# A change to a kernel

A Trainium2 kernel in Tile for eight cores. Each change is traced through the code before it is run; then its result is given, and at the end why.

## The inputs

From the reference program:

~~~python
kernel_name = 'mk_adj_preln_d4_adj_r2_ac5eaf'
~~~

The reference program's inputs, by name, type and shape, before any split over the cores:

~~~text
x: bfloat16 [128, 128, 128]
adj: bfloat16 [128, 128]
L0_gnn_Wg0: bfloat16 [128, 128]
L0_gnn_bg0: bfloat16 [128]
L0_gnn_Wg1: bfloat16 [128, 128]
L0_gnn_bg1: bfloat16 [128]
L0_gnn_Wih: bfloat16 [4, 512, 128]
L0_gnn_Whh: bfloat16 [4, 512, 128]
L0_gnn_bih: bfloat16 [4, 512]
L0_gnn_bhh: bfloat16 [4, 512]
L1_gnn_W1: bfloat16 [128, 128]
L1_gnn_b1: bfloat16 [128]
L1_gnn_W2: bfloat16 [128, 128]
L1_gnn_b2: bfloat16 [128]
L2_gnn_W1: bfloat16 [256, 128]
L2_gnn_b1: bfloat16 [256]
L2_gnn_g1: bfloat16 [256]
L2_gnn_be1: bfloat16 [256]
L2_gnn_W2: bfloat16 [128, 256]
L2_gnn_b2: bfloat16 [128]
L2_gnn_g2: bfloat16 [128]
L2_gnn_be2: bfloat16 [128]
L3_gnn_W1: bfloat16 [128, 256]
L3_gnn_W2: bfloat16 [256, 512]
L3_gnn_W3: bfloat16 [512, 128]
~~~

## The kernel

This version passes the check below. Parts that the changes do not touch are left out, as marked.

~~~python
import numpy as np
from concourse import mybir
F32=mybir.dt.float32; BF16=mybir.dt.bfloat16; I32=mybir.dt.int32
A=mybir.AluOpType; AF=mybir.ActivationFunctionType; AX=mybir.AxisListType
N=128
SC=4.0
F=64
J=16
LAG=2
SHAPES={"cols":([N,64],F32),"lam":([N,F],F32),"SG":([N,64],F32),"e":([N,N+1],F32),"IE":([N,2,N],F32),"BM":([N,2,N],F32),
    "PH":([N,16,2,18],F32),"ST":([N,2,8,2],F32),"Ncf":([N,F],F32),"Nc":([N,F+1],BF16),"iotab":([N,N],BF16),
    "Xn":([N,64],F32),"RS":([N,64],F32),"half":([N,8],F32),
    "lf_W0":([1,2,16],F32),"lf_W1":([1,2,16],F32),"lf_TH":([1,2,16],F32),"lf_FL":([1,1],F32)}
class Eig:
    def __init__(s, tc, pool, psum, adj):
        nc=s.nc=tc.nc; s.tc=tc; s.pool=pool; s.psum=psum
        s.held={}
        def T(n,sh=[N,N],d=F32):
            if n in s.held: return s.held[n]
            t=s.pool.tile(sh,d,name=n)
            return t
        s.T=T
        s.I=T("I"); s.shift=T("shift"); s.iota=T("iota"); s.pts=T("pts",[N,F])
        s.adjb=T("adjb",[N,N],BF16)
        nc.sync.dma_start(s.adjb[:],adj[:,:])
        pl=nc.gpsimd; v=nc.vector
        s.fz=T("fz",[N,512],BF16); v.memset(s.fz[:],0.0)
        rel=T("rel"); fl=dict(allow_small_or_imprecise_dtypes=True)
        pl.iota(rel[:],[[1,N]],base=0,channel_multiplier=-1,**fl)
        v.tensor_scalar(s.I[:],rel[:],0.0,None,A.is_equal)
        s.Ib=T("Ib",[N,N],BF16); v.tensor_scalar(s.Ib[:],rel[:],0.0,None,A.is_equal)
        pl.iota(s.pts[:],[[1,F]],base=0,channel_multiplier=F,**fl)
        pl.iota(s.iota[:],[[1,N]],base=0,channel_multiplier=0,**fl)
        s.pix=T("pix",[N,2]); pl.iota(s.pix[:],[[0,2]],base=0,channel_multiplier=1,**fl)
        v.tensor_scalar(s.shift[:],rel[:],1.0,None,A.is_equal)
    def filler(s,n):
        ft=s.P('fil')
        for a in n: s.mm(ft[:,0:a],s.Ib[:],s.fz[:,0:a])
    def hold(s,names):
        for n in names:
            sh,d=SHAPES.get(n,([N,N],F32)); s.held[n]=s.pool.tile(sh,d,name=n)
    def P(s,tag,n=N):
        return s.psum.tile([N,512],F32,name=tag,tag=tag)
    def mm(s,out,l,r,start=True,stop=True): s.nc.tensor.matmul(out,l,r,start=start,stop=stop)
    def bc(s,ap): return ap.broadcast_to([N,N])
    def setup(s):
        nc=s.nc; v=nc.vector; T=s.T
        s.a=T("a"); v.tensor_copy(s.a[:],s.adjb[:])
        s.filler([512]*9)
        pt=s.P("psA"); nc.tensor.transpose(pt[:,0:N],s.a[:],s.I[:])
        s.filler([512]*5)
        s.at=T("at"); v.tensor_copy(s.at[:],pt[:,0:N])
        c=s.c=T("cols",[N,64]); v.memset(c[:],0.0)
        v.reduce_sum(c[:,0:1],s.a[:],axis=AX.X); v.reduce_sum(c[:,1:2],s.at[:],axis=AX.X)
        jk=s.jk=T("jk")
        v.scalar_tensor_tensor(jk[:],s.a[:],1.0,s.I[:],A.mult,A.mult,accum_out=c[:,2:3])
        deg=c[:,3:4]
        v.tensor_tensor(deg,c[:,0:1],c[:,1:2],A.add); v.tensor_tensor(deg,deg,c[:,2:3],A.subtract)
        v.tensor_scalar(c[:,4:5],deg,1e-30,None,A.max)
        nc.scalar.activation(c[:,5:6],c[:,4:5],AF.Sqrt)
        v.reciprocal(c[:,6:7],c[:,5:6])
        v.tensor_tensor(c[:,9:10],c[:,6:7],c[:,6:7],A.mult); v.tensor_scalar(c[:,9:10],c[:,9:10],c[:,4:5],-0.5,A.mult,A.mult)
        v.scalar_tensor_tensor(c[:,6:7],c[:,9:10],1.5,c[:,6:7],A.add,A.mult)
        v.tensor_scalar(c[:,7:8],deg,0.0,None,A.is_gt)
        di=c[:,8:9]; v.tensor_tensor(di,c[:,6:7],c[:,7:8],A.mult)
        ps=s.P("psB"); s.mm(ps[:,0:N],s.bc(di),s.I[:])
        t=T("As");
        v.tensor_tensor(t[:],s.a[:],s.at[:],A.add)
        v.tensor_scalar(jk[:],s.I[:],deg,2.0,A.mult,A.mult)
        v.tensor_tensor(t[:],jk[:],t[:],A.subtract)
        v.tensor_scalar(t[:],t[:],di,0.5*SC,A.mult,A.mult)
        v.tensor_tensor(t[:],t[:],ps[:,0:N],A.mult)
        v.scalar_tensor_tensor(t[:],s.I[:],-SC,t[:],A.mult,A.add)
        s.As=t
        v.tensor_reduce(c[:,10:11],t[:],AX.X,A.add,apply_absolute_value=True)
        v.scalar_tensor_tensor(jk[:],t[:],1.0,s.I[:],A.mult,A.mult,accum_out=c[:,11:12])
        v.tensor_reduce(c[:,12:13],c[:,11:12],AX.X,A.add,apply_absolute_value=True)
        v.tensor_tensor(c[:,12:13],c[:,10:11],c[:,12:13],A.subtract)
        v.tensor_tensor(c[:,13:14],c[:,11:12],c[:,12:13],A.add)
        v.tensor_tensor(c[:,14:15],c[:,11:12],c[:,12:13],A.subtract)
        ps=s.P("psC"); s.mm(ps[:,0:N],s.bc(c[:,13:14]),s.I[:]); s.mm(ps[:,N:2*N],s.bc(c[:,14:15]),s.I[:])
        v.tensor_reduce(c[:,15:16],ps[:,0:N],AX.X,A.max)
        v.tensor_reduce(c[:,16:17],ps[:,N:2*N],AX.X,A.min)
        v.tensor_tensor(c[:,17:18],c[:,15:16],c[:,16:17],A.subtract)
        v.tensor_scalar(c[:,18:19],c[:,17:18],1.002/(N*F),None,A.mult)
        s.h=c[:,18:19]
        v.tensor_scalar(c[:,19:20],c[:,17:18],-0.001,None,A.mult)
        v.tensor_tensor(c[:,20:21],c[:,16:17],c[:,19:20],A.add); s.lo=c[:,20:21]
        s.lam=T("lam",[N,F]); v.tensor_scalar(s.lam[:],s.pts[:],s.h,s.lo,A.mult,A.add)
    def lanczos(s, steps=N, sturm=True, fill=None, burst=8, hook=None):
        nc=s.nc; v=nc.vector; T=s.T; tc=s.tc; ac=nc.scalar
        X=s.X=T("X"); R=s.R=T("R"); N2=s.N2=T("N2"); gam=s.gam=T("gam"); e2=s.e2=T("e2"); s.ne2=T("ne2")
        W2=128 if sturm else 1
        fill=((),(),(),(512,384),(256,)) if sturm else (((384,),(384,),(128,),(512,512,512)) if hook else ((256,),(256,),(256,),(512,384)))
        BT=T("BT"); sm=T("lsm",[N,16]); jk=T("ljk")
        v.tensor_copy(X[:,0:1],s.I[:,0:1]); v.tensor_copy(BT[:],s.As[:])
        Ib=s.Ib
        v.memset(e2[:,0:1],0.0)
        fz=s.fz
        ft=s.P('fil')
        def filler(n):
            for a in n: s.mm(ft[:,0:a],Ib[:],fz[:,0:a])
        if sturm:
            p=[T("pst%d"%i,[N,F]) for i in range(3)]
            sgn=[T("sgn%d"%i,[N,9*F],BF16) for i in range(2)]
            nc.gpsimd.memset(sgn[0][:,0:F],1.0)
            nc.gpsimd.memset(p[2][:],0.0); nc.gpsimd.memset(p[0][:],1.0)
            psc=T("psc",[N,F]); psc2=T("psc2",[N,F])
            v1=[T("v1%d"%i,[N,F]) for i in range(2)]; us=[T("u%d"%i,[N,F]) for i in range(2)]; prod=T("prod",[N,8*F],BF16)
            cnt=s.P("x5"); s.cntps=cnt
        def st_u(k):
            pk=p[k%3]
            if k%32==0 and k>0:
                pm=p[(k+2)%3]
                v.tensor_tensor(pm[:],pm[:],psc2[:],A.mult)
                v.tensor_tensor(pk[:],pk[:],psc2[:],A.mult)
            v.scalar_tensor_tensor(us[k%2][:],s.lam[:],gam[:,k:k+1],pk[:],A.subtract,A.mult)
            if k>0: ac.activation(v1[k%2][:],p[(k+2)%3][:],AF.Copy,scale=e2[:,k:k+1])
        def st_p(k):
            pk=p[k%3]; pn=p[(k+1)%3]; u=us[k%2]
            if k>0: STADD.tensor_tensor(pn[:],u[:],v1[k%2][:],A.subtract)
            else: v.tensor_copy(pn[:],u[:])
            ch=k//8; sl=k%8; sg=sgn[ch%2]; so=sgn[(ch+1)%2]
            ac.activation(sg[:,(sl+1)*F:(sl+2)*F],pn[:],AF.Sign)
            if sl==7:
                if k<N-1: ac.activation(so[:,0:F],pn[:],AF.Sign)
            m=k%32
            if m==28: v.scalar_tensor_tensor(psc[:],pn[:],-1.0,pn[:],A.mult,A.max)
            elif m==29: v.scalar_tensor_tensor(psc[:],pn[:],-1.0,psc[:],A.mult,A.max)
            elif m==30:
                v.tensor_tensor(psc[:],psc[:],pk[:],A.max)
                v.tensor_scalar(psc2[:].bitcast(I32),psc[:].bitcast(I32),0x7F800000,0x7F800000,A.bitwise_and,A.bitwise_xor)
        def st_c(k):
            ch=k//8; sg=sgn[ch%2]
            (v if ch==15 else nc.gpsimd).tensor_tensor(prod[:],sg[:,0:8*F],sg[:,F:9*F],A.mult)
        def st_m(k):
            ch=k//8
            for j in range(8): s.mm(cnt[:,0:F],Ib[:],prod[:,j*F:(j+1)*F],start=(ch==0 and j==0),stop=(ch==15 and j==7))
        STADD=v
        with tc.manual_schedule(engines={mybir.EngineType.PE,mybir.EngineType.DVE}):
          for k in range(steps):
            x=X[:,k:k+1]; r=R[:,k:k+1]; n2=N2[:,k:k+1]; resc=k%8==7; o=8*(k%2)
            xr=sm[:,o:o+1]; yr=sm[:,o+2:o+3]; y=sm[:,o+3:o+4]
            pa=s.P("psA"); s.mm(pa[:,0:1],s.As[:],x)
            xs=x
            if resc: xs=sm[:,o+4:o+5]; v.tensor_tensor(xs,x,R[:,k-1:k],A.mult)
            if k==0: filler([512]*burst)
            filler(fill[0])
            pn=s.P("n0"); s.mm(pn[:,0:1],s.bc(x),x.broadcast_to([N,1]))
            if k<N-1:
                filler(fill[1])
                pw=s.P("psC"); s.mm(pw[:,0:W2],BT[:],xs.broadcast_to([N,W2]))
            v.tensor_copy(y,pa[:,0:1])
            if hook: hook.pe(k)
            filler(fill[2])
            pd=s.P("psD"); s.mm(pd[:,0:1],s.bc(x),y)
            pb=s.P("psB"); nc.tensor.transpose(pb[:,0:N],x.broadcast_to([N,N]),s.I[:])
            if sturm and k>LAG and (k-LAG)%32 in (28,29,30,31,0): filler(fill[4])
            if sturm and k>=7+LAG+6 and (k-LAG-6)%8==7: st_m(k-LAG-6); filler(fill[3][1:])
            else: filler(fill[3])
            if sturm and k>=LAG: st_u(k-LAG)
            v.reciprocal(r,pn[:,0:1])
            v.tensor_scalar(xr,xs,r,-1.0,A.mult,A.mult)
            ac.copy(n2,pn[:,0:1])
            if hook: hook.a(k)
            v.tensor_scalar(yr,y,r,-1.0,A.mult,A.mult)
            if k<N-1:
                xn=X[:,k+1:k+2]
                v.scalar_tensor_tensor(xn,xr,pd[:,0:1],pw[:,0:1],A.mult,A.add)
                v.scalar_tensor_tensor(BT[:],pb[:,0:N],yr,BT[:],A.mult,A.add)
            ac.activation(gam[:,k:k+1],pd[:,0:1],AF.Copy,scale=r)
            if k>0: nc.gpsimd.tensor_tensor(e2[:,k:k+1],n2,R[:,k-1:k],A.mult)
            if k>0 and k%8==0:
                for _ in range(2): nc.gpsimd.tensor_tensor(e2[:,k:k+1],e2[:,k:k+1],N2[:,k-2:k-1],A.mult)
            if sturm and k>=LAG: st_p(k-LAG)
            if hook: hook.b(k)
            if sturm and k>=7+LAG and (k-LAG)%8==7: st_c(k-LAG)
          if sturm:
            s.neg(steps)
            for j in range(LAG,0,-1):
                st_u(steps-j); st_p(steps-j)
            s.vprep1()
            st_c(steps-1); st_m(steps-1)
            s.vprep()
          else:
            if hook: hook.pe(steps); hook.a(steps); hook.b(steps)
            s.neg(steps)
    def neg(s,steps): s.nc.vector.tensor_scalar(s.ne2[:,0:steps],s.e2[:,0:steps],-1.0,None,A.mult)
    def counts(s):
        s.nc.vector.tensor_copy(s.T("Ncf",[N,F])[:],s.cntps[:,0:F])
    def bprep(s):
        nc=s.nc; v=nc.vector; T=s.T
        s.Nc=T("Nc",[N,F+1],BF16); v.tensor_copy(s.Nc[:,F:F+1],s.pix[:,0:1])
        s.iotab=T("iotab",[N,N],BF16); nc.gpsimd.tensor_copy(s.iotab[:],s.iota[:])
    def bins(s):
        nc=s.nc; v=nc.vector; T=s.T; c=s.c
        nf=T("Ncf",[N,F])
        v.tensor_scalar(s.Nc[:,0:F],nf[:],0.5,64.0,A.mult,A.add)
        last=c[:,22:23]; v.tensor_scalar(last,nf[:,F-1:F],0.5,64.0,A.mult,A.add)
        ps=s.P("psA"); s.mm(ps[:,0:1],s.shift[:],last)
        G2=T("bG2",[N,N],BF16); v.tensor_scalar(G2[:],s.iotab[:],last,None,A.is_lt)
        H=T("bH",[N,N],BF16)
        v.scalar_tensor_tensor(H[:],s.iotab[:],ps[:,0:1],G2[:],A.is_ge,A.mult)
        ps=s.P("psB"); s.mm(ps[:,0:F+1],H[:],s.Nc[:])
        tmp=T("tmpF",[N,F])
        v.tensor_scalar(tmp[:],ps[:,0:F],s.pix[:,0:1],0.0,A.is_le,A.add,accum_out=c[:,31:32])
        v.tensor_scalar(c[:,37:38],ps[:,F:F+1],float(F),c[:,31:32],A.mult,A.add)
        v.tensor_scalar(c[:,37:38],c[:,37:38],-0.5,s.h,A.add,A.mult)
        s.l0=c[:,23:24]; v.tensor_tensor(s.l0,c[:,37:38],s.lo,A.add)
    def vprep1(s):
        nc=s.nc; v=nc.vector; T=s.T
        e=s.e=T("e",[N,N+1]); v.memset(e[:,0:1],1.0); v.memset(e[:,N:N+1],1.0)
        nc.scalar.activation(e[:,1:N],s.ne2[:,1:N],AF.Sqrt,scale=-1.0)
        ie=T("ie",[N,N+1]); v.reciprocal(ie[:],e[:])
        s.ie=ie
    def vprep(s):
        nc=s.nc; v=nc.vector; T=s.T; e=s.e; ie=s.ie
        s.IE=T("IE",[N,2,N]); s.BM=T("BM",[N,2,N])
        nc.gpsimd.tensor_copy(s.IE[:,0,:],ie[:,1:N+1]); nc.gpsimd.tensor_copy(s.IE[:,1,::-1],ie[:,0:N])
        v.tensor_tensor(s.BM[:,0,:],e[:,0:N],ie[:,1:N+1],A.mult); v.memset(s.BM[:,0,0:1],0.0)
        v.tensor_tensor(s.BM[:,1,::-1],e[:,1:N+1],ie[:,0:N],A.mult); v.memset(s.BM[:,1,0:1],0.0)
        S=s.S=8; L=s.L=16
        s.PH=T("PH",[N,2*S,2,L+2]); nc.gpsimd.memset(s.PH[:,:,:,0:2],0.0)
        nc.gpsimd.memset(s.PH[:,:,0,1:2],1.0); nc.gpsimd.memset(s.PH[:,:,1,0:1],1.0)
        s.ST=T("ST",[N,2,S,2]); nc.gpsimd.memset(s.ST[:],0.0); nc.gpsimd.memset(s.ST[:,:,0,0:1],1.0)
    def vecs(s):
        nc=s.nc; v=nc.vector; T=s.T; c=s.c; S=s.S; L=s.L; PH=s.PH; ST=s.ST; e=s.e
        D=T("D"); v.tensor_scalar(D[:],s.gam[:],s.l0,-1.0,A.subtract,A.mult)
        C=T("C",[N,2,N])
        v.tensor_tensor(C[:,0,:],D[:],s.IE[:,0,:],A.mult); v.tensor_tensor(C[:,1,:],D[:,::-1],s.IE[:,1,:],A.mult)
        Cv=C[:].rearrange("p d (s l) -> p (d s) l",l=L); Bv=s.BM[:].rearrange("p d (s l) -> p (d s) l",l=L)
        bc2=lambda ap: ap.unsqueeze(2).broadcast_to([N,2*S,2])
        t1=T("vt1",[N,2*S,2]); t2=[T("vt2%d"%i,[N,2*S,2]) for i in range(2)]
        for i in range(L):
            v.tensor_tensor(t2[i%2][:],bc2(Bv[:,:,i]),PH[:,:,:,i],A.mult)
            v.tensor_tensor(t1[:],bc2(Cv[:,:,i]),PH[:,:,:,i+1],A.mult)
            v.tensor_tensor(PH[:,:,:,i+2],t1[:],t2[i%2][:],A.subtract)
        M=T("vM",[N,2*S,2,2]); mx=T("vmx",[N,2*S]);
        v.tensor_reduce(mx[:],PH[:,:,:,L:L+2],AX.XY,A.max,apply_absolute_value=True)
        v.reciprocal(mx[:],mx[:])
        v.tensor_tensor(M[:],PH[:,:,:,L+1:L-1:-1],mx[:].unsqueeze(2).unsqueeze(3).broadcast_to([N,2*S,2,2]),A.mult)
        Mv=M[:].rearrange("p (d s) b c -> p d s b c",d=2)
        u1=T("vu1",[N,2,2]); u2=T("vu2",[N,2,2])
        for k in range(S-1):
            v.tensor_tensor(u1[:],Mv[:,:,k,0,:],ST[:,:,k,0:1].broadcast_to([N,2,2]),A.mult)
            v.tensor_tensor(u2[:],Mv[:,:,k,1,:],ST[:,:,k,1:2].broadcast_to([N,2,2]),A.mult)
            v.tensor_tensor(ST[:,:,k+1,:],u1[:],u2[:],A.add)
        STv=ST[:].rearrange("p d s c -> p (d s) c")
        w1=T("vw1",[N,2*S,L+1]); w2=T("vw2",[N,2*S,L+1])
        v.tensor_tensor(w1[:],PH[:,:,0,1:],STv[:,:,0:1].broadcast_to([N,2*S,L+1]),A.mult)
        nc.gpsimd.tensor_tensor(w2[:],PH[:,:,1,1:],STv[:,:,1:2].broadcast_to([N,2*S,L+1]),A.mult)
        v.tensor_tensor(w1[:],w1[:],w2[:],A.add)
        R=T("vR",[N,2,N]); Rv=R[:].rearrange("p d (s l) -> p (d s) l",l=L)
        v.reciprocal(Rv,w1[:,:,1:])
        v.tensor_tensor(Rv,w1[:,:,0:L],Rv,A.mult)
        v.memset(R[:,:,N-1:N],0.0)
        wf=s.P("x5")
        for i in range(10): s.mm(wf[:,0:N],s.I[:],R[:,i%2,:])
        g=T("g"); g2=T("g2")
        v.tensor_tensor(g[:,0:N-1],e[:,1:N],R[:,1,N-2::-1],A.mult); v.memset(g[:,N-1:N],0.0)
        v.tensor_tensor(g2[:,1:N],e[:,1:N],R[:,0,0:N-1],A.mult)
        v.tensor_tensor(g[:],D[:],g[:],A.subtract)
        v.tensor_tensor(g[:,1:N],g[:,1:N],g2[:,1:N],A.subtract)
        ga=T("ga"); v.scalar_tensor_tensor(ga[:],g[:],-1.0,g[:],A.mult,A.max)
        v.tensor_reduce(c[:,24:25],ga[:],AX.X,A.min)
        oh=g2; v.tensor_scalar(oh[:],ga[:],c[:,24:25],None,A.is_equal)
        zf=T("zf"); zb=T("zb")
        v.tensor_tensor_scan(zf[:],R[:,1,::-1],oh[:],0.0,A.mult,A.add)
        v.tensor_tensor_scan(zb[:,::-1],R[:,0,::-1],oh[:,::-1],0.0,A.mult,A.add)
        z=s.z=T("z"); v.tensor_tensor(z[:],zf[:],zb[:],A.add); v.tensor_tensor(z[:],z[:],oh[:],A.subtract)
        v.scalar_tensor_tensor(ga[:],z[:],1.0,z[:],A.mult,A.mult,accum_out=c[:,25:26])
        v.scalar_tensor_tensor(g[:],g[:],1.0,oh[:],A.mult,A.mult,accum_out=c[:,32:33])
        nc.scalar.activation(c[:,26:27],c[:,25:26],AF.Sqrt); v.reciprocal(c[:,27:28],c[:,26:27])
        v.tensor_scalar(z[:],z[:],c[:,27:28],None,A.mult)
        s.lamz=c[:,35:36]
        v.tensor_tensor(c[:,34:35],c[:,27:28],c[:,27:28],A.mult); v.tensor_tensor(c[:,34:35],c[:,34:35],c[:,32:33],A.mult)
        v.tensor_tensor(s.lamz,s.l0,c[:,34:35],A.subtract)
        ps=s.P("psD"); s.mm(ps[:,0:N],s.bc(s.l0),s.I[:])
        s.lmx=T("lmx",[N,1]); v.tensor_reduce(s.lmx[:],ps[:,0:N],AX.X,A.max)
        xt=s.P("psA"); nc.tensor.transpose(xt[:,0:N],s.X[:],s.I[:])
        QT=s.QT=T("QT"); v.tensor_copy(QT[:],xt[:,0:N])
        v.scalar_tensor_tensor(g[:],QT[:],1.0,QT[:],A.mult,A.mult,accum_out=c[:,28:29])
        nc.scalar.activation(c[:,29:30],c[:,28:29],AF.Sqrt); v.reciprocal(c[:,30:31],c[:,29:30])
        v.tensor_scalar(QT[:],QT[:],c[:,30:31],None,A.mult)
        pz=s.P("psB"); nc.tensor.transpose(pz[:,0:N],z[:],s.I[:])
        sel=T("sel",[N,4])
        for i,cc in enumerate((64,32,16)): nc.gpsimd.tensor_tensor(sel[:,i:i+1],s.I[:,cc-1:cc],s.I[:,cc:cc+1],A.add)
        nc.gpsimd.tensor_copy(sel[:,3:4],s.I[:,0:1])
        ps=s.P("x5"); s.mm(ps[:,0:4],QT[:],sel[:])
        qc=s.qc=T("qc",[N,4]); v.tensor_copy(qc[:],ps[:,0:4])
        ZT=T("ZT"); v.tensor_copy(ZT[:],pz[:,0:N])
        pu=s.P("psC"); pt=s.P("psD"); s.mm(pu[:,0:N],QT[:],ZT[:]); s.mm(pt[:,0:N],ZT[:],QT[:])
        s.U=T("U"); s.UT=T("UT"); nc.scalar.copy(s.U[:],pu[:,0:N]); nc.scalar.copy(s.UT[:],pt[:,0:N])
        s.gaps(s.lamz,0)
    def gaps(s,lam,it):
        nc=s.nc; v=nc.vector
        LR=s.LR=s.T("LR%d"%it); W=s.W=s.T("Wg%d"%it)
        pc=s.P("fil"); s.mm(pc[:,0:N],s.bc(lam),s.I[:])
        nc.scalar.copy(LR[:],pc[:,0:N])
        v.scalar_tensor_tensor(W[:],LR[:],lam,s.I[:],A.subtract,A.add)
        v.reciprocal(W[:],W[:])
        nc.gpsimd.tensor_tensor(W[:],W[:],s.I[:],A.subtract)
    def refine(s,it):
        nc=s.nc; v=nc.vector; c=s.c; ac=nc.scalar
        if it==0: s.rt=[s.T("rt%d"%i) for i in range(5)]
        AX_,GL,D,E,jk=s.rt; W=s.W; LR=s.LR
        pa=s.P("psA"); s.mm(pa[:,0:N],s.As[:],s.U[:]); pg=s.P("psB"); s.mm(pg[:,0:N],s.U[:],s.U[:])
        ac.copy(AX_[:],pa[:,0:N])
        v.tensor_tensor(GL[:],pg[:,0:N],LR[:],A.mult)
        pb=s.P("psC"); s.mm(pb[:,0:N],s.U[:],AX_[:])
        wf=s.P("x5")
        for i in range(3): s.mm(wf[:,0:N],s.I[:],GL[:])
        v.scalar_tensor_tensor(jk[:],pg[:,0:N],1.0,s.I[:],A.mult,A.mult,accum_out=c[:,33:34])
        v.tensor_scalar(c[:,36:37],c[:,33:34],-0.5,1.5,A.mult,A.add)
        ac.activation(D[:],s.I[:],AF.Copy,scale=c[:,36:37])
        v.tensor_tensor(E[:],pb[:,0:N],GL[:],A.subtract)
        v.tensor_tensor(E[:],E[:],W[:],A.mult)
        v.tensor_scalar(E[:],E[:],0.5,-0.5,A.min,A.max)
        v.tensor_tensor(E[:],E[:],D[:],A.add)
        pu=s.P("psA"); pt=s.P("psD"); s.mm(pu[:,0:N],s.UT[:],E[:]); s.mm(pt[:,0:N],E[:],s.UT[:])
        if it==0:
            v.scalar_tensor_tensor(jk[:],pb[:,0:N],1.0,s.I[:],A.mult,A.mult,accum_out=c[:,32:33])
            v.reciprocal(c[:,34:35],c[:,33:34]); v.tensor_tensor(c[:,38:39],c[:,32:33],c[:,34:35],A.mult)
        ac.copy(s.U[:],pu[:,0:N]); ac.copy(s.UT[:],pt[:,0:N])
        if it==0: s.gaps(c[:,38:39],1)
    def raw(s,pack):
        nc=s.nc; v=nc.vector; c=s.c; T=s.T
        qc=s.qc
        w=T("sw",[N,16])
        v.tensor_scalar(w[:,1:2],s.lmx[:],SC,None,A.add)
        v.tensor_tensor(w[:,2:3],w[:,1:2],w[:,1:2],A.mult)
        ps=s.P("psB"); s.mm(ps[:,0:4],s.U[:],qc[:])
        sv=T("sv",[N,4]); v.tensor_copy(sv[:],ps[:,0:4])
        sq=T("sq",[N,4]); v.tensor_tensor(sq[:],sv[:],sv[:],A.mult)
        m=T("smk",[N,4])
        for i,cc in ((0,64),(1,32),(2,16)):
            v.tensor_scalar(w[:,4+i:5+i],sq[:,i:i+1],s.ne2[:,cc:cc+1],-1.0/1.136e-13,A.mult,A.mult)
        v.tensor_scalar(m[:,0:3],w[:,4:7],w[:,2:3],None,A.is_gt); v.memset(m[:,3:4],1.0)
        v.tensor_scalar(w[:,8:11],m[:,0:3],-1.0,1.0,A.mult,A.add)
        v.tensor_tensor(w[:,11:12],w[:,8:9],w[:,9:10],A.mult)
        v.tensor_tensor(w[:,12:13],w[:,11:12],w[:,10:11],A.mult)
        v.tensor_tensor(m[:,1:2],m[:,1:2],w[:,8:9],A.mult)
        v.tensor_tensor(m[:,2:3],m[:,2:3],w[:,11:12],A.mult)
        v.tensor_copy(m[:,3:4],w[:,12:13])
        v.tensor_scalar(sq[:,0:3],sv[:,0:3],0.0,-2.0,A.is_ge,A.mult)
        v.tensor_scalar(sq[:,0:3],sq[:,0:3],1.0,None,A.add)
        v.tensor_scalar(sq[:,3:4],sv[:,3:4],0.0,2.0,A.is_ge,A.mult)
        v.tensor_scalar(sq[:,3:4],sq[:,3:4],-1.0,None,A.add)
        v.tensor_tensor(pack[:,N:N+4],sq[:],m[:],A.mult)
        v.tensor_copy(pack[:,0:N],s.UT[:])
class Tracker:
    def __init__(s,e):
        s.e=e; nc=s.nc=e.nc; v=nc.vector; T=e.T
        s.G=T("G"); s.Xn=T("Xn",[N,64]); s.RS=T("RS",[N,64]); s.trk=T("trk",[N,16*8]); s.half=T("half",[N,1])
        v.tensor_copy(s.G[:],e.I[:]); v.memset(e.SG[:],0.0); v.memset(s.half[:],0.5); v.memset(e.SG[:,0:1],1.0); v.memset(s.trk[:,0:1],-2e-6)
    def pe(s,k):
        k-=1
        if k<1: return
        s.pg=s.e.P("x5"); s.e.mm(s.pg[:,0:N-k],s.e.bc(s.Xn[:,k:k+1]),s.G[:,k:])
    def a(s,k):
# ... lines 361 to 366 left out
        G=s.G; q=s.Xn[:,k:k+1]; m=N-k; pg=s.pg; al=pg[:,0:1]
# ... lines 368 to 374 left out
    def b(s,k):
        e=s.e; v=s.nc.vector; k-=1
        if k<1: return
        G=s.G; m=N-k; t=s.trk[:,16*(k%8):16*(k%8)+16]; pg=s.pg
        v.reciprocal(t[:,4:5],t[:,3:4])
        v.tensor_scalar(t[:,6:7],t[:,5:6],t[:,4:5],-1.0,A.mult,A.mult)
        v.scalar_tensor_tensor(G[:,k+1:],pg[:,1:m],t[:,6:7],G[:,k+1:],A.mult,A.add)
class Leaf:
    n=16; ITERS=30
    fresh=True
    def __init__(s,e): s.e=e; s.nc=e.nc; s.T=e.T
    def again(s): s.fresh=True
    def prep(s):
# ... lines 388 to 397 left out
        for k in range(n):
            pk=p[k%3]; pm=p[(k+2)%3]; pn=p[(k+1)%3]
            v.scalar_tensor_tensor(u[:],lam[:],d[:,k:k+1],pk[:],A.subtract,A.mult)
            v.scalar_tensor_tensor(pn[:],pm[:],s.ne[:,k:k+1],u[:],A.mult,A.add)
            nc.scalar.activation(sg[:,(k+1)*F:(k+2)*F],pn[:],AF.Sign)
        pr=T("lf_pr",[N,n*F],BF16)
        v.tensor_tensor(pr[:],sg[:,0:n*F],sg[:,F:(n+1)*F],A.mult)
# ... lines 405 to 408 left out
        on=T("lf_on",[N,1]); v.memset(on[:],1.0)
# ... lines 410 to 421 left out
    def twist(s,it):
# ... lines 423 to 435 left out
        v.tensor_tensor(g,qf,qb,A.add); v.tensor_tensor(g,g,D,A.subtract)
        v.tensor_scalar(g2,g,-1.0,None,A.mult); v.tensor_tensor(g2,g,g2,A.max)
        v.scalar_tensor_tensor(g2,e.iota[0:n,0:n],1e-9,g2,A.mult,A.add)
        v.tensor_reduce(c[:,0:1],g2,AX.X,A.min)
        v.tensor_scalar(g2,g2,c[:,0:1],None,A.is_equal)
        v.scalar_tensor_tensor(g,g,1.0,g2,A.mult,A.mult,accum_out=c[:,1:2])
# ... lines 442 to 446 left out
        v.scalar_tensor_tensor(g,z,1.0,z,A.mult,A.mult,accum_out=c[:,2:3])
# ... lines 448 to 452 left out
    def iterate(s,it,pool=False):
# ... lines 454 to 457 left out
        SQ=s.SQ; S=s.S; V=s.V; W=s.W[it%2]; Wo=s.W[(it+1)%2]; TH=s.TH; th=TH[:,0,:]
        o=32*(it%2); sc=lambda i,j=1: S[:,o+i:o+i+j]
        w=W[:,0,:]; vv=V[:,0,:]; a=sc(6); d1=sc(7)
        v.tensor_tensor(SQ[:,0:2,:],W[:],W[:],A.mult)
        v.tensor_reduce(sc(25),w,AX.X,A.max,apply_absolute_value=True)
        v.tensor_tensor(SQ[:,2:4,:],SQ[:,0:2,:],TH[:],A.mult)
        v.tensor_reduce(sc(20),SQ[:,0,:],AX.X,A.max)
        v.tensor_reduce(sc(0,4),SQ[:],AX.X,A.add)
        v.reciprocal(sc(4,2),sc(0,2))
# ... lines 467 to 471 left out
        v.scalar_tensor_tensor(V[:,1,:],vv,1.0,vv,A.mult,A.mult,accum_out=sc(8))
        v.tensor_scalar(sc(8),sc(8),1e-36,None,A.max)
        v.scalar_tensor_tensor(V[:,2,:],V[:,1,:],1.0,th,A.mult,A.mult,accum_out=sc(9))
        v.reciprocal(sc(10),sc(8))
# ... lines 476 to 487 left out
        v.tensor_scalar(sc(19),sc(15),0.0,0.5,A.is_ge,A.subtract)
        v.scalar_tensor_tensor(sc(21),sc(15),-1.0,sc(15),A.mult,A.max)
        v.tensor_scalar(sc(22),sc(14),-1e8,1e8,A.mult,A.add)
        v.scalar_tensor_tensor(sc(19),sc(16),sc(22),sc(19),A.mult,A.mult)
# ... lines 492 to 495 left out
        v.scalar_tensor_tensor(V[:,8,:],w,sc(22),V[:,8,:],A.mult,A.add)
        v.tensor_scalar(V[:,6,:],V[:,6,:],sc(22),1.0,A.max,A.min)
        v.scalar_tensor_tensor(V[:,3,:],sc(19).broadcast_to([1,n]),sc(23),V[:,2,:],A.mult,A.add)
        v.tensor_scalar(sc(28),sc(14),1e-8,None,A.add)
# ... lines 500 to 509 left out
    def finish(s,pack):
        e=s.e; nc=s.nc
        on=s.T("lf_o1",[1,N]); nc.vector.memset(on[:],1.0)
        ps=e.P("psC"); e.mm(ps[:,0:1],on[:],s.FL[:])
        nc.vector.tensor_copy(pack[:,N+7:N+8],ps[:,0:1])
# ... lines 515 to 517 left out
RG=[list(range(8))]
B=16
s_end=object(); ST1=1; ST3=2
class Net:
    def __init__(s, tc, pool, psum, ins, e):
        s.nc=tc.nc; s.tc=tc; s.pool=pool; s.psum=psum; s.ins=ins; s.e=e; s.i=0; s.evi=0
        s.tags=["n0","n1"]; s.evm=None; s.keep={}; s.pat="va"
    def T(s,n,sh,d=BF16):
        if n in s.keep: return s.keep[n]
        return s.pool.tile(sh,d,name=n)
    def hold(s,n,sh,d=BF16): s.keep[n]=s.pool.tile(sh,d,name=n)
    def np(s,d=F32):
        t=s.tags[s.i%len(s.tags)]; s.i+=1
        return s.psum.tile([N,512] if d==F32 else [N,1024],d,name=t,tag=t)
    def mm(s,out,l,r,start=True,stop=True): s.nc.tensor.matmul(out,l,r,start=start,stop=stop)
    def ev(s,out,in_,relu=False,bias=None,eng=None):
        nc=s.nc
        eng=eng or s.evm
        if eng is None:
            eng=s.pat[s.evi%len(s.pat)]; s.evi+=1
        if eng=="a":
            nc.scalar.activation(out,in_,AF.Relu if relu else AF.Identity,bias=bias if bias is not None else 0.0)
        elif relu:
            if bias is None: nc.vector.tensor_scalar(out,in_,0.0,None,A.max)
            else: nc.vector.tensor_scalar(out,in_,bias,0.0,A.add,A.max)
        elif bias is not None: nc.vector.tensor_scalar(out,in_,bias,None,A.add)
        else: nc.vector.tensor_copy(out,in_)
    def w(s,n,sh,src):
        t=s.T("w_"+n,sh); s.nc.sync.dma_start(t[:],src); return t
# ... lines 547 to 579 left out
        on=T("on2",[N,2],F32); nc.gpsimd.memset(on[:],1.0)
# ... lines 581 to 617 left out
    def l0(s):
# ... lines 619 to 634 left out
        for p in range(1,5):
            nw=N//p; sizes={1:[4]*7,2:[7]*4,3:[10,9,9],4:[14,14]}[p]
            G=[]; b0=0
            for nb in sizes: G.append(dict(b=b0,nb=nb,h=None,c=None)); b0+=nb
            for t in range(p):
                for S in G:
# ... lines 641 to 643 left out
                    for gi,nm in ((0,"i"),(2,"g"),(1,"f"),(3,"o")):
                        if nm=="f" and t==0: continue
                        ps=s.np(); pv=ps[:,0:n].rearrange("p (a b) -> p a b",b=nw)
                        s.mm(pv,s.wihT[:,4*(p-1)+gi,:],x,True,t==0)
# ... lines 648 to 671 left out
    def take4(s,main=False):
        nc=s.nc; v=nc.vector; T=s.T; pl=nc.gpsimd; ac=nc.scalar
        r3=s.rcv[:,0:4,:].rearrange("p a (b c) -> p (a b) c",c=N)
        sm=T("l1sm",[N,B],F32); sq=T("l1sq",[N,B],F32); jk=T("l1jk",[N,N]); jk2=T("l1jk2",[N,N])
        for b in range(B):
            ac.activation(s.x1[:,b,:],r3[:,b,:],AF.Copy,accum_out=sm[:,b:b+1])
            if main or b%2==0: ac.activation(jk[:],r3[:,b,:],AF.Square,accum_out=sq[:,b:b+1])
            else: v.scalar_tensor_tensor(jk2[:],r3[:,b,:],1.0,r3[:,b,:],A.mult,A.mult,accum_out=sq[:,b:b+1])
        mv=T("l1mv",[N,3,B],F32)
# ... lines 681 to 683 left out
        pl.tensor_tensor(mv[:,1,:],mv[:,2,:],mv[:,1,:],A.subtract)
        pl.tensor_scalar(mv[:,1,:],mv[:,1,:],0.0,1e-5,A.max,A.add)
        r=T("l1r",[N,2,B],F32);
        ac.activation(mv[:,2,:],mv[:,1,:],AF.Sqrt); v.reciprocal(r[:,0,:],mv[:,2,:])
        pl.tensor_tensor(r[:,1,:],mv[:,0,:],r[:,0,:],A.mult); pl.tensor_scalar(r[:,1,:],r[:,1,:],-1.0,0.0,A.mult,A.add)
        for b in range(B):
            if main or b%2==0: ac.activation(s.h[:,b,:],r3[:,b,:],AF.Relu,bias=r[:,1,b:b+1],scale=r[:,0,b:b+1])
            else:
                v.tensor_scalar(s.h[:,b,:],r3[:,b,:],r[:,0,b:b+1],r[:,1,b:b+1],A.mult,A.add)
                v.tensor_scalar(s.h[:,b,:],s.h[:,b,:],0.0,None,A.max)
    def ln(s,src,nm,B=B,h=None):
        nc=s.nc; v=nc.vector; T=s.T
# ... lines 696 to 704 left out
        for b in range(B):
            if b%2==0 or s.evm: nc.scalar.activation(h[:,b,:],src[:,b,:],AF.Relu,bias=nb[:,b:b+1],scale=r[:,b:b+1])
            else:
                v.tensor_scalar(h[:,b,:],src[:,b,:],r[:,b:b+1],nb[:,b:b+1],A.mult,A.add)
                v.tensor_scalar(h[:,b,:],h[:,b,:],0.0,None,A.max)
        return h
    def warm(s,k,src):
        ft=s.psum.tile([N,512],F32,name="fil",tag="fil")
        for i in range(k): s.mm(ft[:],s.e.Ib[:],src)
    def lng(s,src,nm,g):
# ... lines 715 to 722 left out
        for b in range(4*g,4*g+4):
            if b%2==0: nc.scalar.activation(s.h[:,b,:],src[:,b,:],AF.Relu,bias=nb[:,b:b+1],scale=r[:,b:b+1])
            else:
                v.tensor_scalar(s.h[:,b,:],src[:,b,:],r[:,b:b+1],nb[:,b:b+1],A.mult,A.add)
                v.tensor_scalar(s.h[:,b,:],s.h[:,b,:],0.0,None,A.max)
    def agg(s,out,h,g,rhs):
        ps=s.np()
        for j in range(4): s.mm(ps[:,j*N:(j+1)*N],h[:,4*g+j,:],rhs)
        s.ev(out,ps[:])
    def addT(s,dst,src,hT,B=B):
        nc=s.nc
        for g in range(B//4):
            pt=s.np(BF16)
            for j in range(4): nc.tensor.transpose(pt[:,j*N:(j+1)*N],hT[:,4*g+j,:],s.e.Ib[:])
            f="p a b -> p (a b)"
            nc.vector.tensor_tensor(dst[:,4*g:4*g+4,:].rearrange(f),pt[:,0:512],src[:,4*g:4*g+4,:].rearrange(f),A.add)
# ... lines 739 to 756 left out
    def drive(gens,stagger):
        t=0; gens=list(gens); live=set(range(len(gens)))
        while live:
            for g in sorted(live):
                if t>=g*stagger and next(gens[g],s_end) is s_end: live.discard(g)
            t+=1
    def bnx(s,st,k,nm):
# ... lines 764 to 781 left out
    def l2(s):
# ... lines 783 to 785 left out
        def part(g):
            yield from s.l1b(g)
            s.lng(s.x2,"l2",g)
            yield
            ag=T("ag2_%d"%g,[N,512]); s.agg(ag[:],h,g,s.ahT[:])
            yield
            s.warm(1,ag[:])
            for a in range(2):
                ps=s.np(); s.mm(ps[:],s.w1T[:,a,:],ag[:])
                v.bn_stats(st[:,a,g,:],ps[:])
                nc.scalar.copy(xw[:,a,g*512:(g+1)*512],ps[:])
            yield
# ... lines 798 to 804 left out
        for g in range(4):
            sl=slice(g*512,(g+1)*512)
            nc.scalar.activation(hh[:,0,sl],xw[:,0,sl],AF.Relu,bias=sh[:,0:1],scale=sc[:,0:1])
            v.tensor_scalar(hh[:,1,sl],xw[:,1,sl],sc[:,1:2],sh[:,1:2],A.mult,A.add)
            v.tensor_scalar(hh[:,1,sl],hh[:,1,sl],0.0,None,A.max)
            ps=s.np(); s.mm(ps[:],s.w2T[:,0,:],hh[:,0,sl],True,False); s.mm(ps[:],s.w2T[:,1,:],hh[:,1,sl],False,True)
            s.warm(1,hh[:,1,sl])
# ... lines 812 to 821 left out
        def add(g):
            ps=s.np()
            for j in range(4):
                s.mm(ps[:,j*N:(j+1)*N],o[:,4*g+j,:],dg[:],j==0,False)
            s.mm(ps[:],s.ones1[:],row[:].unsqueeze(1).broadcast_to([1,4,N]),False,True)
            v.tensor_tensor(s.x3[:,4*g:4*g+4,:].rearrange(f),ps[:],s.x2[:,4*g:4*g+4,:].rearrange(f),A.add)
        s.add=add
    def l3(s,out):
        nc=s.nc; v=nc.vector; T=s.T; e=s.e; tc=s.tc; f="p a b -> p (a b)"; h=s.h
        every=[nc.dram_tensor("every%d"%g,[8,4,N,N],BF16) for g in range(4)]; mine=[T("mine%d"%g,[N,4,N]) for g in range(4)]
        with tc.collective(replica_groups=RG,shared_outs=[t[:] for t in every],sems=4) as cc:
            EP=mybir.EngineType
# ... lines 834 to 901 left out
LEAF=5; TRK=6; MAIN=7; NL=28
def input_shard_spec():
    return {}
def kernel(tc, ins, outs):
    nc=tc.nc
    pid=nc.partition_id()
    with tc.sbuf_pool(name="sb",bufs=1) as pool, tc.psum_pool(name="ps",bufs=1) as psum:
# ... lines 909 to 911 left out
        pack=pool.tile([N,N+8],BF16,name="pack"); nc.gpsimd.memset(pack[:],0.0)
        n.snd=pool.tile([N,8,512],BF16,name="snd"); n.rcv=pool.tile([N,8,512],BF16,name="rcv"); nc.gpsimd.memset(n.snd[:],0.0)
        n.on1=pool.tile([1,N],BF16,name="on1"); nc.gpsimd.memset(n.on1[:],1.0)
# ... lines 915 to 920 left out
        CUT=26
        def arm(p): e.pool=n.pool=p
        with tc.sbuf_pool(name="sb2",bufs=1) as pool2:
            arm(pool2)
            with tc.If(pid!=MAIN) as c1:
# ... lines 926 to 929 left out
                with c2.Else():
                    with tc.If(pid==LEAF) as c3:
                        e.lanczos(steps=17,sturm=False)
                        lf.prep(); nc.gpsimd.memset(e.SG[:],0.0)
                        for i in range(CUT): lf.iterate(i)
                    with c3.Else():
                        e.lanczos(steps=64,sturm=False,hook=Tracker(e))
                        nc.gpsimd.memset(e.T("lf_FL")[:],1.0)
                        for i in range(2):
# ... lines 939 to 961 left out
~~~

## The check

Each version is built for the chip and then run in the instruction-level simulator with its race detector on. The run must end, and the outputs must be finite and agree with the reference within bounds. A version can fail by a data race, a semaphore race, a deadlock, NaN or inf, wrong values, a read of memory that it has not written, or a refusal by the build. The simulator fills memory that was never written with NaN and refuses most reads of bytes that still belong to an earlier tile. Tile gives a tile its slot at its first write; tiles of one tag take their slots in the order in which the code first writes them, while other ready work may be reordered; a deadlock over slots is found when the kernel is built.

## Change 1, to the kernel above

~~~diff
--- before.py
+++ after.py
@@ -105,7 +105,7 @@
             sgn=[T("sgn%d"%i,[N,9*F],BF16) for i in range(2)]
             nc.gpsimd.memset(sgn[0][:,0:F],1.0)
             nc.gpsimd.memset(p[2][:],0.0); nc.gpsimd.memset(p[0][:],1.0)
-            psc=T("psc",[N,F]); psc2=T("psc2",[N,F])
+            psc=T("psc",[N,F]); psa=T("psa",[N,F]); psc2=T("psc2",[N,F])
             v1=[T("v1%d"%i,[N,F]) for i in range(2)]; us=[T("u%d"%i,[N,F]) for i in range(2)]; prod=T("prod",[N,8*F],BF16)
             cnt=s.P("x5"); s.cntps=cnt
         def st_u(k):
@@ -125,11 +125,11 @@
             if sl==7:
                 if k<N-1: ac.activation(so[:,0:F],pn[:],AF.Sign)
             m=k%32
-            if m==28: v.scalar_tensor_tensor(psc[:],pn[:],-1.0,pn[:],A.mult,A.max)
-            elif m==29: v.scalar_tensor_tensor(psc[:],pn[:],-1.0,psc[:],A.mult,A.max)
-            elif m==30:
-                v.tensor_tensor(psc[:],psc[:],pk[:],A.max)
-                v.tensor_scalar(psc2[:].bitcast(I32),psc[:].bitcast(I32),0x7F800000,0x7F800000,A.bitwise_and,A.bitwise_xor)
+            if m==28: ac.activation(psc[:],pn[:],AF.Abs)
+            elif m==29:
+                ac.activation(psa[:],pn[:],AF.Abs)
+                nc.gpsimd.tensor_tensor(psc[:],psc[:],psa[:],A.max)
+            elif m==31: v.tensor_scalar(psc2[:].bitcast(I32),psc[:].bitcast(I32),0x7F800000,0x7F800000,A.bitwise_and,A.bitwise_xor)
         def st_c(k):
             ch=k//8; sg=sgn[ch%2]
             (v if ch==15 else nc.gpsimd).tensor_tensor(prod[:],sg[:,0:8*F],sg[:,F:9*F],A.mult)
@@ -155,7 +155,7 @@
             filler(fill[2])
             pd=s.P("psD"); s.mm(pd[:,0:1],s.bc(x),y)
             pb=s.P("psB"); nc.tensor.transpose(pb[:,0:N],x.broadcast_to([N,N]),s.I[:])
-            if sturm and k>LAG and (k-LAG)%32 in (28,29,30,31,0): filler(fill[4])
+            if sturm and k>LAG and (k-LAG)%32 in (31,0): filler(fill[4])
             if sturm and k>=7+LAG+6 and (k-LAG-6)%8==7: st_m(k-LAG-6); filler(fill[3][1:])
             else: filler(fill[3])
             if sturm and k>=LAG: st_u(k-LAG)
~~~

### Trace

1. The diff, hunk by hunk.
   - Hunk 1 adds the SBUF tile `psa`, [128,64] fp32 (256 bytes per partition), beside `psc` and `psc2`.
   - Hunk 2, in `st_p`: at m==28 ScalarE writes `psc` with `AF.Abs`. At m==29 ScalarE writes `psa` and GpSimd takes the maximum of `psc` and `psa` into `psc`. The bit operation that writes `psc2` stays on VectorE and moves from m==30 to m==31; the m==30 maximum goes.
   - Hunk 3: the matmul filler `filler(fill[4])`, bank `fil`, stays only for (k-LAG)%32 in (31,0) and goes for 28, 29 and 30.

2. Do the old and new `psc` hold the same number? In `st_p(k)` the new polynomial is `pn=p[(k+1)%3]`.
   - Old, k=28: pn is p[29%3]=p[2], and max(-pn,pn) gives |p[2]|.
   - Old, k=29: pn is p[30%3]=p[0], and max(-pn,psc) covers only the negative side.
   - Old, k=30: `pk=p[30%3]`=p[0] is the same polynomial, and max(psc,pk) covers the positive side. The total is max(|pn28|,|pn29|).
   - New, k=28: |p[2]| into `psc`. New, k=29: |p[0]| into `psa`, then the maximum.
   - Both give the same total, so the scale's exponent is unchanged. The Trainium skill's ScalarE page lists abs at the 1-ULP generation budget, and only the exponent field survives `0x7F800000`. A power-of-two scale taken one binade off would leave signs unchanged and shift magnitudes by a factor of two.

3. Is `psc2` ready for its reader? The reader is `st_u(k)` with `if k%32==0 and k>0`, so k=32, 64 and 96.
   - First trip: `st_p(31)` is called in loop iteration 33 (LAG=2), and `st_u(32)` in iteration 34. The write at m==31 therefore precedes the read in program order. Both are VectorE instructions, VectorE is manually scheduled in code order, and Tile tracks the read-after-write through `psc2`.
   - Middle trip: `st_p(63)` in iteration 65, `st_u(64)` in iteration 66.
   - Last used trip: `st_p(95)` in iteration 97, `st_u(96)` in iteration 98.
   - Tail: the `for j in range(LAG,0,-1)` loop reaches `st_p(126)` and `st_p(127)`. m==31 at k=127 writes a `psc2` that nobody reads. Its source is `psc` from k=124 and 125, traced in iterations 126 and 127, so it reads written bytes.
   - The first read of `psc2` is always preceded by a write.

4. Does every reader of `psc` and `psa` see a written tile? `psa` is written whole at m==29 just before the GpSimd read, and nothing else reads it. `psc` is written whole at m==28, then rewritten by GpSimd in place with identical access patterns for input and output. `psc` crosses ScalarE to GpSimd to VectorE, and each crossing is a tile dependency that Tile turns into a semaphore wait. The bitcast view names the same tile, as it did at m==30. No stale read follows.

5. Can the next cycle overwrite `psc` early? The next ScalarE write is at k=60, and the previous VectorE read at k=31. That write-after-read crosses engines and belongs to the tile's tracked access history. `psa` at k=61 likewise follows the GpSimd read from k=29. `psc2` rewritten at k=63 follows its VectorE readers at k=32 on the same engine.

6. Do the new ScalarE reads of `pn` lose to a later write of p?
   - k=28 reads p[2]. `st_p(31)` writes `p[32%3]`=p[2] three steps on, so VectorE must wait for that Abs.
   - k=29 reads p[0]. `st_p(32)` writes `p[33%3]`=p[0].
   - The rescale at k=32 writes `pm=p[34%3]`=p[1] and `pk=p[2]`; p[1] is pn30 and p[2] is pn31, neither being a source of a pending Abs that Tile does not know.
   - These writes-after-reads resemble the one with the existing `AF.Sign` reading the same `pn`, and the closing mechanism is the tracked access to p.

7. Could the new cross-engine chain close a cycle with the fixed PE and VectorE orders? Abs at k=28 and 29 needs only pn, which VectorE wrote earlier. The GpSimd maximum needs only those two Abs results. VectorE at m==31 waits for GpSimd, two iterations later.
   - GpSimd's neighbours are the `e2` products, which need `n2` from ScalarE and `R[:,k-1:k]`, and `st_c`, which needs Sign outputs.
   - Here `st_c(31)` is written after `st_p(31)`, while the maximum was written in `st_p(29)`. None of these needs `psc2`.
   - VectorE's wait therefore points only at older work. The chain is acyclic in program order.

8. Are the new operands legal? `AF.Abs` reads SBUF fp32 and writes SBUF fp32. The ScalarE page lists abs as a filler function in every set, so it brings no foreign table, and a missing set would be loaded by the compiler's pass. `nc.gpsimd.tensor_tensor(psc,psc,psa,A.max)` touches SBUF only, so GpSimd's ban on PSUM is not met. Integer bit operations on `psc` are the instruction that was already at m==30, with the same shapes.
   - `psa` differs from the PSUM tag `psA` by case and lives in the SBUF pool. Growth is 256 bytes; the total cannot be formed from the printed lines, and parts of `kernel` are left out.

9. What did the removed filler carry? `filler(fill[4])` multiplies `Ib` by the zero tile `fz` into `ft`, one `fil` tile taken once in `lanczos`, and no code reads those results. For the kept cases `fill[4]` is (256,) under sturm, so the index is valid. Removing matmuls at 28, 29 and 30 removes no producer that a reader waits on. PE then runs `st_m` or `fill[3]` directly; `cnt` accumulates in `x5`, another bank, and its start and stop flags are untouched.

10. Could anything overflow because the scale is taken a step later? Application still happens at k%32==0 with the value from steps 28 and 29, so growth between rescalings is unchanged. The Sign inputs stay the same numbers up to exact scaling.

11. Weighing. No step leaves a fault. The riskiest new access is the VectorE read of `psc` at m==31 after the GpSimd in-place maximum, closed by the tile dependency on `nc.gpsimd.tensor_tensor(psc[:],psc[:],psa[:],A.max)` and by `st_u` at k%32==0 being traced later. What remains is small: the unseen SBUF total, or a builder objection to Abs or the GpSimd maximum. The forecast is that the version passes.

Verdict before the run: it passes the check (chance of passing: 90 in 100).

### Result

The version was refused by the build.

~~~text
AssertionError: tensor_tensor on nc.gpsimd: max with in0 dt.float32, in1 dt.float32 and out dt.float32 has no Pool-engine datapath: with a floating-point out the Pool engine runs only pow, or add, subtract and mult on floating-point inputs (neuron-cc: NCC_IBIR766 "the Pool engine only supports pow/add/subtract/mult for float TensorTensor", or NCC_IXCG966 / NCC_IXCG083 when in0 is a 32- or 64-bit integer); use nc.vector.tensor_tensor
~~~

## Trying a fix

The message names an instruction on `nc.gpsimd`: a `tensor_tensor` with `max`, where in0, in1 and out are all float32. For a `tensor_tensor`, a floating-point out on the Pool engine allows only pow, or add, subtract and mult on floating-point inputs. The change adds exactly one such line, `nc.gpsimd.tensor_tensor(psc[:],psc[:],psa[:],A.max)` in `st_p` at m==29, first reached at k=29; `psc` and `psa` are both [N,F] tiles in F32. Step 8 looked only at the memory space of the operands, and step 11 left a builder objection as a remainder. The maximum needs an engine that has it. VectorE runs the same operation, as the old m==30 line did, and both Abs calls can stay on ScalarE. The other printed GpSimd `tensor_tensor` calls use mult, add or subtract.

~~~diff
--- before.py
+++ after.py
@@ -129,5 +129,5 @@
             elif m==29:
                 ac.activation(psa[:],pn[:],AF.Abs)
-                nc.gpsimd.tensor_tensor(psc[:],psc[:],psa[:],A.max)
+                v.tensor_tensor(psc[:],psc[:],psa[:],A.max)
             elif m==31: v.tensor_scalar(psc2[:].bitcast(I32),psc[:].bitcast(I32),0x7F800000,0x7F800000,A.bitwise_and,A.bitwise_xor)
         def st_c(k):
~~~

The only float maximum in a GpSimd `tensor_tensor` is gone, and its VectorE form already stood in the kernel. VectorE now waits at m==29 for two Abs results, whose inputs it wrote earlier, so its fixed order gains no cycle; Tile tracks `psc` and `psa` across the engines. The build stopped early, so `AF.Abs`, the 256 bytes of `psa` and the simulator run remain untested. These risks are small. Chance of passing: 88 in 100.

The patched version passed the check.

The run confirms that moving the one maximum to VectorE cures the fault; `AF.Abs` and `psa` built and passed with it, but the patched version was not run on a chip. It gives up the GpSimd part of the change, and VectorE now waits for both Abs results at m==29. The maximum could also stand on VectorE at m==31, just before the bit operation, which no run tested.

## Why change 1 failed

The rule that decides the case comes from the builder's message: what the Pool engine can run depends on the instruction, the operator and the dtypes, not only on where the operands lie. Before the change these maxima were written on `v`, so the rule never applied to them. The build stopped at the refused instruction, so that run tested no timing, race or value of the change.

On a chip. The build refuses this version, so no program exists and nothing reaches a chip.

The trace in hindsight. Step 8 went wrong. It checked only that the operands of the GpSimd maximum lie in SBUF, and took the operator for granted. The printed code offered a hint, not proof: the Pool `tensor_tensor` calls in view use mult, add and subtract, as in `e2`, `sel`, `W` and `mv`. A Pool maximum does appear in `pl.tensor_scalar(mv[:,1,:],mv[:,1,:],0.0,1e-5,A.max,A.add)`, but that is another instruction. Step 11 listed a builder objection to the GpSimd maximum as a remaining risk, yet gave it little weight.

Step 2 holds: at old k=29 max(-pn,psc) covers the negative side of the new polynomial, and the m==30 maximum with `pk` adds the positive side. Steps 3 and 6 hold for the patched version too. In steps 4, 5 and 7 the GpSimd stage drops out: `psc` and `psa` cross from ScalarE straight to VectorE, and VectorE's wait moves from m==31 to m==29, still on older work.

To carry over. When a float elementwise operation is moved to `nc.gpsimd`, check the operator as well as the memory: for a `tensor_tensor` with floating-point out the build accepts only pow, or add, subtract and mult on floating-point inputs, and refuses max.
